# A change to a kernel

A Trainium2 kernel in Tile for eight cores. Each change is traced through the code before it is run; then its result is given, and at the end why.

## The reference

~~~python
import numpy as np
import jax
import jax.numpy as jnp
def _softmax(x, axis=-1):
    return jax.nn.softmax(x, axis=axis)
def _gelu(x):
    return jax.nn.gelu(x, approximate=True)
def _silu(x):
    return jax.nn.silu(x)
def _sigmoid(x):
    return jax.nn.sigmoid(x)
def _layernorm(x, axis=-1, eps=1e-05):
    m = jnp.mean(x, axis=axis, keepdims=True)
    v = jnp.var(x, axis=axis, keepdims=True)
    return (x - m) / jnp.sqrt(v + eps)
def _scatter_add(tgt, idx, src, axis=0):
    return tgt.at[idx].add(src)
def _segment_sum(src, seg, n):
    return jax.ops.segment_sum(src, seg, n)
kernel_name = 'mk_adj_resnorm_d1_adj_r2_d9d0b1'
def setup_float32(seed: int=0):
    np.random.seed(seed)
    _w = jnp.asarray
    def _rec_inputs():
        import jax
        import jax.numpy as jnp
        _gk = jax.random.key(0)
        x = -0.0005207 + 1.001 * jax.random.normal(jax.random.fold_in(_gk, 1), (8192, 128), jnp.float32)
        _a = jax.random.bernoulli(jax.random.fold_in(_gk, 2), 0.000488281, (8192, 8192))
        _a = jnp.logical_or(_a, jnp.swapaxes(_a, -1, -2))
        _a = jnp.logical_or(_a, jnp.eye(8192, dtype=bool))
        _af = _a.astype(jnp.float32)
        adj = _af
        return (x, adj)
    x, adj = _rec_inputs()
    def _L0_gnn_setup():
        import jax, jax.numpy as jnp
        import numpy as np
        NEG_INF = -9000000000000000.0
        NEG_SLOPE = 0.2
        key = jax.random.key(0)
        k1, k2, k3, k4 = jax.random.split(key, 4)
        N, d_in, d_out = (4096, 128, 128)
        x = jax.random.normal(k1, (N, d_in), dtype=jnp.float32)
        adj = jax.random.randint(k2, (N, N), 0, 2).astype(jnp.float32)
        W = jax.random.normal(k3, (d_in, d_out), dtype=jnp.float32) * (1.0 / np.sqrt(d_in))
        a = jax.random.normal(k4, (2 * d_out,), dtype=jnp.float32) * (1.0 / np.sqrt(2 * d_out))
        return {'x': x, 'adj': adj, 'W': W, 'a': a}
    _L0_gnn_all = _L0_gnn_setup()
    _L0_gnn_in = {k: v for k, v in _L0_gnn_all.items() if k in ('W', 'a')}
    del _L0_gnn_all
    return {'x': x, 'adj': adj, 'L0_gnn_W': _L0_gnn_in['W'], 'L0_gnn_a': _L0_gnn_in['a']}
def reference_float32(x, adj, L0_gnn_W, L0_gnn_a):
    import jax
    import jax.numpy as jnp
    def _L0_gnn_ref(x, adj, W, a):
        import jax, jax.numpy as jnp
        import numpy as np
        NEG_INF = -9000000000000000.0
        NEG_SLOPE = 0.2
        d_out = W.shape[1]
        Wh = x @ W
        e_src = Wh @ a[:d_out]
        e_dst = Wh @ a[d_out:]
        e = jax.nn.leaky_relu(e_src[:, None] + e_dst[None, :], NEG_SLOPE)
        N = Wh.shape[0]
        mask = (adj > 0) | jnp.eye(N, dtype=bool)
        e = jnp.where(mask, e, NEG_INF)
        alpha = jax.nn.softmax(e, axis=1)
        h = alpha @ Wh
        return h
    x = _layernorm(x + _L0_gnn_ref(x, adj, L0_gnn_W, L0_gnn_a), axis=-1)
    return x
_drawn_inputs = setup_float32
def setup_float32(seed=0):
    import zlib
    import numpy as np
    out = dict(_drawn_inputs(seed))
    spreads = {}
    factors = {}
    for name, (base, spread) in spreads.items():
        noise = np.random.default_rng([zlib.crc32(name.encode()), seed]).standard_normal(out[name].shape)
        drawn = base * np.exp(spread * noise) if base else spread * noise
        out[name] = jnp.asarray(drawn.astype(out[name].dtype))
    for name, factor in factors.items():
        out[name] = (out[name] * factor).astype(out[name].dtype)
    return out
def setup_inputs():
    return {k: jnp.asarray(v).astype(jnp.bfloat16) for k, v in setup_float32(0).items()}
def reference(**inputs):
    out = reference_float32(**{k: v.astype(jnp.float32) for k, v in inputs.items()})
    return jax.tree.map(lambda v: v.astype(jnp.bfloat16), out)
~~~

## The kernel

This version passes the check below.

~~~python
from concourse import bass, mybir
from concourse.libnrt import PhysicalAddress, get_dma_mask_from_physical, logical_to_physical_core_id
BF = mybir.dt.bfloat16
F32 = mybir.dt.float32
Alu = mybir.AluOpType
Act = mybir.ActivationFunctionType
AX = mybir.AxisListType
ENG = mybir.EngineType
D = 128
R = 1024
RT = R // 128
U = 32
NP = 4
PC = 2
NO = RT // PC
LIM = 40.0
LOGK = -40.0
TCLIP = 100.0
SMIN = -LIM - 0.625
def input_shard_spec():
    return {"adj": (("core_a", "core_b", "hbm"), None), "x": (("core_a", "core_b", "hbm"), None)}
def kernel(tc, ins, outs):
    nc = tc.nc
    x, adj, W, a = ins["x"], ins["adj"], ins["L0_gnn_W"], ins["L0_gnn_a"]
    out = outs[0]
    SYNC = mybir.DependencyInfo(mybir.DependencyClass.Sync, mybir.DependencyReason.DATA)
    LAG = 4
    order, nb = [], 0
    for c in range(16):
        order.append((0, c))
        if c not in (4, 7, 10, 13):
            order.append((1, nb))
            nb += 1
    order += [(1, c) for c in range(nb, 16)]
    batches = [[u, u + 1] for u in range(0, 32, 2)]
    POOL_UNITS = {1, 4, 6, 9, 11, 14, 16, 18, 21, 23, 25}
    NBUF = 13
    with (
        tc.sbuf_pool(name="const", bufs=1) as cp,
        tc.sbuf_pool(name="adjp", bufs=NBUF) as ap_,
        tc.sbuf_pool(name="work", bufs=3) as wp,
        tc.psum_pool(name="psum", bufs=1) as pp,
        tc.manual_schedule(),
    ):
        def const(name, shape, dtype=F32):
            return cp.tile(shape, dtype, name=name)
        x_own = const("x_own", [128, RT, D], BF)
        w_sb = const("w_sb", [128, D], BF)
        a_sb = const("a_sb", [128, 2, D], BF)
        ident = const("ident", [128, 128], BF)
        ident_f = const("ident_f", [128, 128])
        zero = const("zero", [128, 512], BF)
        eps = const("eps", [128, 1])
        ones = const("ones", [128, 1], BF)
        smin = const("smin", [128, 2])
        logk = const("logk", [128, 1])
        prod = const("prod", [128, 2, D])
        wa = const("wa", [128, 2])
        wa4 = const("wa4", [128, 4], BF)
        wlo = const("wlo", [128, 2])
        wsb = const("wsb", [128, 2, 128], BF)
        wmean = const("wmean", [128, 1])
        wc = const("wc", [128, D], BF)
        xT = [const(f"xT{al}", [128, 2, 64, 4], BF) for al in range(2)]
        xTn = [xT[n // 4][:].rearrange("d h q t -> d (h q t)")[:, n % 4 * 128:n % 4 * 128 + 128] for n in range(RT)]
        xTo = [xT[al][:].rearrange("d h q t -> d t (h q)") for al in range(2)]
        xw_own = [const(f"xw_own{k}", [128, 2, D], BF) for k in range(NP)]
        xw = const("xw", [128, NP, 8, 2, D], BF)
        c_own = const("c_own", [128, RT])
        bt = const("bt", [128, 8, 2, RT])
        b_col, tcol = bt[:, :, 0, :], bt[:, :, 1, :]
        bt_own = const("bt_own", [128, 2, RT])
        bo, t_own = bt_own[:, 0, :], bt_own[:, 1, :]
        s_own = const("s_own", [128, RT])
        ts0 = const("ts0", [128, RT, 4])
        rb = const("rb", [128, 2, 2, 256], BF)
        adjd = const("adjd", [128, RT], BF)
        ro = const("ro", [128, RT])
        wo = const("wo", [128, RT])
        nod = const("nod", [128, RT])
        dfix = const("dfix", [128, RT])
        dg = const("dg", [128, RT, 128], BF)
        rec = const("rec", [128, D + 1])
        every = const("every", [128, 8, RT, D], BF)
        y_all = const("y_all", [128, RT, D], BF)
        xc = const("xc", [128, RT, D])
        xs = const("xs", [128, RT])
        xm = const("xm", [128, RT])
        zs = const("zs", [128, RT, 2, 64])
        v = const("v", [128, RT, D])
        s_cl = [zs[:, 0:4].rearrange("p t h q -> p (t h q)"), v[:, 0:4].rearrange("p t d -> p (t d)")]
        vj = const("vj", [128, PC, D], BF)
        ss = const("ss", [128, RT])
        tclip = const("tclip", [128, RT])
        sq = const("sq", [128, 8, RT])
        okp = const("okp", [128, 1])
        okb = const("okb", [128, 1], BF)
        cnt = const("cnt", [1, 1], mybir.dt.int32)
        rstd = const("rstd", [128, RT])
        rs = const("rs", [128, RT])
        nc.sync.dma_start(out=x_own[:].rearrange("p (a t) d -> p a t d", a=2), in_=x[:, :].rearrange("(a p t) d -> p a t d", a=2, t=4))
        nc.scalar.dma_start(out=w_sb[:], in_=W[:, :])
        nc.sync.dma_start(out=a_sb[:], in_=a[:].rearrange("(o k d) -> o k d", o=1, k=2).to_broadcast([128, 2, D]))
        adj_v = adj[:, :].rearrange("(a p t) (r k j) -> p a t k r j", a=2, t=4, r=8, k=NP)
        adj_t = []
        def load_adj(after=None, part=None):
            u = len(adj_t) - (part == 1)
            if part != 1:
                adj_t.append(ap_.tile([128, 4, 2, 256], BF, name="at"))
            at = adj_t[u]
            al, c = order[u]
            k, r = c // 4, c % 4 * 2
            i = slice(0, 2) if part is None else slice(part, part + 1)
            ld = nc.sync.dma_start(out=at[:, :, i], in_=adj_v[:, al, :, k, r:r + 2, :][:, :, i])
            if after is not None:
                tc.add_manual_dep(ld.ins, after.ins.name, SYNC, reason="behind the exchange")
        for _ in range(2):
            load_adj()
        load_adj(part=0)
        pid = nc.sync.partition_id()
        nc.gpsimd.memset(ident[:], 1.0)
        nc.gpsimd.affine_select(out=ident[:], in_=ident[:], pattern=[[-1, 128]], compare_op=Alu.is_equal,
                                fill=0.0, base=0, channel_multiplier=1)
        nc.vector.memset(zero[:], 0.0)
        nc.vector.memset(logk[:], LOGK)
        nc.vector.memset(smin[:, 0:1], -SMIN)
        nc.vector.memset(smin[:, 1:2], LOGK - 0.8 * SMIN)
        nc.vector.memset(eps[:], 1e-5)
        nc.vector.memset(ones[:], 1.0)
        nc.vector.tensor_copy(ident_f[:], ident[:])
        y_every = nc.dram_tensor("y_every", [128, 8, RT * D], BF)
        ccm = tc.collective(replica_groups=[list(range(8))], shared_outs=[bt[:], xw[:], every[:], y_every[:]], sems=2 + NP + NO)
        cc = ccm.__enter__()
        PT = [pp.tile([128, 2, 1024], BF, name=f"pt{i}") for i in range(3)]
        def pt_bf(i):
            return PT[i % 3][:].rearrange("p h (e t q) -> p h e t q", e=4, t=4)
        def pt_f32(i):
            return PT[i % 3][:].bitcast(F32)
        zT = [pp.tile([128, 512], F32, name=f"zT{al}") for al in range(2)]
        sc = zT[1][:, 256:256 + RT * 4].rearrange("p (n k) -> p n k", k=4)
        for _ in range(6):
            nc.tensor.matmul(zT[1][:, :], zero[:, 0:128], zero[:], start=True, stop=True)
        nc.vector.tensor_tensor(prod[:], a_sb[:], w_sb[:].rearrange("p (o d) -> p o d", o=1).to_broadcast([128, 2, D]),
                                Alu.mult)
        nc.vector.tensor_reduce(out=wa[:], in_=prod[:], axis=AX.X, op=Alu.add)
        ptx = [PT[h][:].rearrange("p a (k r) -> p a k r", r=128) for h in range(2)]
        for h in range(2):
            for k in range(4):
                nc.tensor.transpose(ptx[h][:, 0, k, :], x_own[:, h * 4 + k, :], ident[:])
        nc.scalar.activation(vj[:, 0, :], w_sb[:], Act.Copy, accum_out=wmean[:])
        nc.vector.tensor_copy(xTo[0], ptx[0][:, 0, 0:4])
        nc.scalar.copy(xTo[1], ptx[1][:, 0, 0:4])
        nc.gpsimd.tensor_copy(wa4[:, 0:2], wa[:])
        nc.gpsimd.tensor_tensor(wlo[:], wa[:], wa4[:, 0:2], Alu.subtract)
        nc.gpsimd.tensor_copy(wa4[:, 2:4], wlo[:])
        nc.scalar.mul(wmean[:], wmean[:], -1.0 / D)
        nc.scalar.activation(wc[:], w_sb[:], Act.Identity, bias=wmean[:])
        for n in range(RT):
            nc.tensor.matmul(sc[:, n, :], xTn[n], wa4[:], start=True, stop=True)
        for k in range(2):
            nc.vector.tensor_scalar(wsb[:, k, :], zero[:, 0:128], wa4[:, 2 * k:2 * k + 1], None, Alu.add)
        nc.vector.tensor_copy(ts0[:], sc)
        t_inst = nc.vector.tensor_tensor(t_own, ts0[:, :, 1], ts0[:, :, 3], Alu.add)
        nc.vector.tensor_scalar(tclip[:], t_own, TCLIP, -TCLIP, Alu.min, Alu.max)
        nc.scalar.activation(bo, tclip[:], Act.Exp, bias=logk[:], scale=0.8)
        nc.scalar.activation(c_own[:], tclip[:], Act.Exp, scale=0.2)
        pw = pt_f32(0).rearrange("p a (n d) -> p a n d", d=D)
        sbc = [zT[0][:], pt_f32(2)[:, 0, :]]
        def pw_of(n):
            return zT[1][:, n * 128:(n + 1) * 128] if n < 2 else pw[:, n // 4, n % 4, :]
        def mm_xw(n):
            nc.tensor.matmul(pw_of(n), xTn[n], wc[:], start=True, stop=True)
        mm_xw(0)
        mm_xw(1)
        for al in range(2):
            for h in range(2):
                for k in range(2):
                    nc.tensor.matmul(sbc[al][:, h * 256:(h + 1) * 256], wsb[:, k, :],
                                     xT[al][:, h].rearrange("d q t -> d t q"),
                                     start=k == 0, stop=k == 1)
        for n in range(2, RT):
            mm_xw(n)
        def evac_xw(k, engine):
            c = c_own[:, 2 * k:2 * k + 2]
            if k == 1:
                pass
            elif engine is nc.vector:
                nc.vector.tensor_copy(xw_own[k][:, :, D - 1], c)
            else:
                nc.scalar.copy(xw_own[k][:, :, D - 1], c)
            for e in range(2):
                n = 2 * k + e
                src, dst = pw_of(n)[:, 0:D - 1], xw_own[k][:, e, 0:D - 1]
                if engine is nc.vector:
                    last = nc.vector.tensor_scalar(dst, src, c[:, e:e + 1], None, Alu.mult)
                else:
                    last = nc.scalar.activation(dst, src, Act.Copy, scale=c[:, e:e + 1])
            return last
        nc.scalar.activation(s_cl[0], sbc[0], Act.Relu, bias=smin[:, 0:1])
        e_inst = evac_xw(0, nc.vector)
        nc.vector.tensor_scalar(s_cl[1], sbc[1], SMIN, None, Alu.max)
        inc = cc.remote_dma_broadcast_einops(
            bt[:].rearrange("p r i n -> p r (i n)"), bt_own[:].rearrange("p i n -> p (i n)"), remote_sem=cc.sems[0],
            repeat="R p f -> S p R f")
        def send_xw(k):
            inc = cc.remote_dma_broadcast_einops(
                xw[:, k].rearrange("p r e d -> p r (e d)"), xw_own[k][:].rearrange("p n d -> p (n d)"),
                remote_sem=cc.sems[1 + k], repeat="R p f -> S p R f")
            cc.wait_inc(cc.sems[1 + k], inc, acquire=[xw[:, k]])
        send_xw(0)
        cc.wait_inc(cc.sems[0], inc, acquire=[bt[:]])
        for al in range(2):
            rba = rb[:, al].rearrange("p h f -> p (h f)")
            nc.scalar.activation(rba, s_cl[al], Act.Exp, bias=(smin[:, 1:2], logk[:])[al], scale=-0.8)
        for k in range(1, NP):
            evac_xw(k, nc.scalar)
        nc.gpsimd.tensor_copy(rec[:, 0:D - 1], ident_f[:, 0:D - 1])
        nc.gpsimd.tensor_scalar(rec[:, D - 1:D], ident_f[:, D - 1:D], 1.0, None, Alu.subtract)
        nc.gpsimd.tensor_copy(rec[:, D:D + 1], ident_f[:, D - 1:D])
        def scores():
            nc.vector.tensor_tensor(s_own[:], ts0[:, :, 0], ts0[:, :, 2], Alu.add)
            nc.vector.tensor_scalar(wo[:], s_own[:], SMIN, None, Alu.max)
        def diagonal():
            nc.vector.tensor_scalar(nod[:], adjd[:], 0.0, None, Alu.is_le)
            nc.vector.tensor_tensor(wo[:], bo, ro[:], Alu.max)
            nc.vector.tensor_tensor(dfix[:], wo[:], nod[:], Alu.mult)
        def in_range():
            nc.vector.tensor_tensor(sq[:], tcol, tcol, Alu.mult)
            nc.vector.tensor_scalar(sq[:], sq[:], LIM * LIM, None, Alu.is_le)
            nc.vector.tensor_reduce(out=okp[:], in_=sq[:], axis=AX.XY, op=Alu.min)
            nc.vector.tensor_copy(okb[:], okp[:])
        def diag_matrix(n):
            nc.scalar.activation(dg[:, n, :], ident[:], Act.Copy, scale=dfix[:, n:n + 1])
        def row_sum(t):
            nc.scalar.activation(xc[:, t, :], x_own[:, t, :], Act.Copy, accum_out=xs[:, t:t + 1])
        def center(t):
            nc.scalar.activation(xc[:, t, :], x_own[:, t, :], Act.Identity, bias=xm[:, t:t + 1])
        vjobs = {2: scores, 6: diagonal, 12: in_range}
        sjobs = {3: [lambda: [row_sum(t) for t in range(3)]],
                 4: [lambda: nc.scalar.activation(ro[:], wo[:], Act.Exp, bias=logk[:], scale=-0.8), lambda: [row_sum(t) for t in range(3, 5)]],
                 5: [lambda: [row_sum(t) for t in range(5, 8)]],
                 6: [lambda: nc.scalar.mul(xm[:], xs[:], -1.0 / D), lambda: [center(t) for t in range(2)]],
                 7: [lambda: [diag_matrix(n) for n in range(4)]], 8: [lambda: [diag_matrix(n) for n in range(4, 8)]],
                 9: [lambda: [center(t) for t in range(2, 5)]], 10: [lambda: [center(t) for t in range(5, 8)]]}
        pts, pTs, gts = {}, {}, {}
        def tile_of(c, e):
            return c // 4, c % 4 * 2 + e // 2, e % 2
        def stage_tr(u):
            at = adj_t[u]
            pt = pt_bf(u + 1)
            for e in range(4):
                for t in range(4):
                    for h in range(2):
                        q = slice(h * 64, (h + 1) * 64)
                        nc.tensor.transpose(pt[:, h, e, t, :], at[q, t, e // 2, e % 2 * 128:e % 2 * 128 + 128], ident[q, q])
            pts[u] = pt
        def stage_g(u):
            al, c = order[u]
            if al:
                return
            gt = wp.tile([128, 2, 2, 4, 256], BF, name="gt", bufs=7)
            gts[c] = gt
            for e in range(4):
                k, r, e2 = tile_of(c, e)
                n = 2 * k + e2
                nc.vector.tensor_scalar(gt[:, :, :, e, :].rearrange("p a h f -> p (a h) f"),
                                        rb[:].rearrange("p a h f -> p (a h) f"), b_col[:, r, n:n + 1], None, Alu.max)
        def stage_ew(u):
            al, c = order[u]
            pT = wp.tile([128, 2, 4, 256], BF, name="pT", bufs=7)
            g = gts[c][:, al].rearrange("p h e r -> p (h e r)")
            f = lambda ap: ap.rearrange("p h e r -> p (h e r)")
            pin = pts[u].rearrange("p h e t q -> p (h e t q)")
            if u in POOL_UNITS:
                av = wp.tile([128, 2048], BF, name="av", bufs=2)
                nc.scalar.activation(av[:], pin, Act.Sign)
                last = nc.gpsimd.tensor_tensor(f(pT[:]), av[:], g, Alu.mult)
            else:
                last = nc.vector.tensor_tensor(f(pT[:]), pin, g, Alu.min)
            pTs[u] = pT
            return last
        done = [0, 0]
        def stage_mm(u, part=None):
            al, c = order[u]
            for e in range(4):
                k, r, e2 = tile_of(c, e)
                w = 256 if part is None else 128
                p = pTs[u][:, :, e, w * (part or 0):w * (part or 0) + w].rearrange("p h (t q) -> p t h q", q=64)
                nc.tensor.matmul(zT[al][:, 2 * w * (part or 0):2 * w * (part or 0) + 2 * w], xw[:, k, r, e2, :], p,
                                 start=(not done[al] and e == 0), stop=(part is not None or done[al] == (15, 13)[al] and e == 3), skip_group_check=part is not None)
            if part == 0:
                return
            done[al] += 1
            if done[al] == 12:
                for n in range(4 * al, 4 * al + 4):
                    h, q0 = n % 4 // 2, n % 2 * 32
                    z = zT[al][:].rearrange("d (t h q) -> d t h q", h=2, q=64)
                    nc.tensor.matmul(
                        z[:, :, h, q0:q0 + 32], xw_own[n // 2][:, n % 2, :], dg[:, n, :].rearrange("k (q t) -> k t q", t=4),
                        start=False, stop=False, skip_group_check=True)
        out_v = out[:, :].rearrange("(r a p t) d -> p a r t d", r=8, a=2, t=4)
        def evac_z(t0, n):
            al, f = t0 // 4, t0 % 4 * 128
            for i, copy in enumerate((nc.scalar.copy, nc.vector.tensor_copy)):
                t = t0 + i * n // 2
                c = f + i * n * 64
                copy(zs[:, t:t + n // 2].rearrange("p t h q -> p (t h q)"), zT[al][:, c:c + n * 64])
        def project(t0, n, slot):
            ph = pt_f32(slot).rearrange("p a (b d) -> p (a b) d", d=1024 // n)
            for k in range(n):
                nc.tensor.matmul(ph[:, k, 0:D + 1], zs[:, t0 + k, :, :].rearrange("p h q -> p (h q)"), rec[:], start=True, stop=True)
            return ph
        def residual(t0, n, ph):
            nc.vector.reciprocal(rs[:, t0:t0 + n], ph[:, :, D])
            for k in range(n):
                t = t0 + k
                nc.vector.scalar_tensor_tensor(v[:, t, :], ph[:, k, 0:D], rs[:, t:t + 1], xc[:, t, :], Alu.mult, Alu.add)
                nc.scalar.activation(vj[:, k % PC, :], v[:, t, :], Act.Square, accum_out=ss[:, t:t + 1])
            ts_ = slice(t0, t0 + n)
            nc.scalar.activation(rstd[:, ts_], ss[:, ts_], Act.Sqrt, bias=eps[:], scale=1.0 / D)
        def finish(t0, n, engine):
            ts_ = slice(t0, t0 + n)
            nc.vector.reciprocal(rstd[:, ts_], rstd[:, ts_])
            for t in range(t0, t0 + n):
                engine.tensor_scalar(y_all[:, t, :], v[:, t, :], rstd[:, t:t + 1], None, Alu.mult)
        def to_rank0(cs):
            for arm in tc.SwitchCoreId([ENG.Pool, ENG.SP]):
                rank = arm.logical % 8
                first = arm.logical - rank
                node = arm.node_id_4
                dst = logical_to_physical_core_id(first, node)
                for c in cs:
                    ts_ = slice(c * PC, (c + 1) * PC)
                    al, t0 = c * PC // 4, c * PC % 4
                    sem = cc.sems[1 + NP + c]
                    if rank:
                        pa = PhysicalAddress.from_phys(dst, node_id=node)
                        cc.remote_dma(every[:, rank, ts_, :], y_all[:, ts_, :], remote_sem=sem, pid=pa.pnc, routing_id=pa.rid,
                                      dma_engine_mask=get_dma_mask_from_physical(int(arm) % 128, dst))
                    else:
                        inc = sum(bin(get_dma_mask_from_physical(logical_to_physical_core_id(first + r, node), dst)).count("1")
                                  for r in range(1, 8))
                        cc.wait_inc(sem, inc, acquire=[every[:, 1:8, ts_, :]])
                        nc.sync.dma_start(out=out_v[:, al, 0, t0:t0 + PC, :], in_=y_all[:, ts_, :])
                        nc.sync.dma_start(out=out_v[:, al, 1:8, t0:t0 + PC, :], in_=every[:, 1:8, ts_, :])
        load_adj(after=t_inst, part=1)
        done_units = []
        sched = {}
        for b, us in enumerate(batches):
            for u in us:
                sched.setdefault(b + (1 if u not in POOL_UNITS else 3), []).append(u)
        stage_g(0)
        stage_g(1)
        for b in range(len(batches) + 1):
            us = batches[b] if b < len(batches) else []
            for u in us:
                stage_tr(u)
                if b == 0:
                    for _ in range((3, 9)[u]):
                        nc.tensor.matmul(zT[1][:], zero[:, 0:128], zero[:], start=True, stop=True)
            ew = sorted(us, key=lambda u: u not in POOL_UNITS)
            for u in ew:
                if u not in POOL_UNITS:
                    stage_ew(u)
            for u in ew:
                if u in POOL_UNITS:
                    stage_ew(u)
            if b in vjobs:
                vjobs[b]()
            for u in batches[b + 1] if b + 1 < len(batches) else []:
                stage_g(u)
            if b in (0, 4, 7):
                if b == 0:
                    nc.vector.tensor_copy(xw_own[1][:, :, D - 1], c_own[:, 2:4])
                send_xw({0: 1, 4: 2, 7: 3}[b])
            while len(adj_t) < min(U, [8, 9, 12, 14, 16][b] if b < 5 else U, len(done_units) + 2 + NBUF):
                load_adj()
            if b == 2:
                nc.sync.dma_start(
                    out=adjd[:], in_=adj[:, :].flatten()[bass.ds(pid * R, R, 8 * R + 1)].rearrange("(n p) -> p n", n=RT))
            done_units.extend(us)
            if b == 13:
                nc.scalar.activation(rs[:, 0:1], eps[:], Act.Sqrt)
            for job in sjobs.get(b, []):
                job()
            if us and us[-1] == U - 1:
                ph = project(0, 4, 0)
                cn = pt_f32(0)[0:1, 0, 200:201]
                nc.tensor.matmul(cn, okb[:], ones[:], start=True, stop=True)
                nc.vector.tensor_copy(cnt[:], cn)
                residual(0, 4, ph)
            for u in sched.get(b, []):
                if u < U - 2:
                    stage_mm(u)
                if done[0] == 16 and u == 26:
                    evac_z(0, 4)
        last = [U - 2, U - 1]
        for u in last:
            stage_mm(u, 0)
        evac_z(4, 2)
        for u in last:
            stage_mm(u, 1)
        ph2 = project(4, 2, 1)
        finish(0, 4, nc.gpsimd)
        to_rank0([0, 1])
        residual(4, 2, ph2)
        evac_z(6, 2)
        ph3 = project(6, 2, 2)
        finish(4, 2, nc.vector)
        to_rank0([2])
        residual(6, 2, ph3)
        finish(6, 2, nc.vector)
        to_rank0([3])
        safe = nc.values_load(cnt[0:1, 0:1], min_val=0, max_val=128)
        with tc.If(safe < 128):
            def flat(dtype):
                at = ap_.tile([128, 4, 2, 256], BF, name="at")
                return at[:].rearrange("p t r c -> p (t r c)").bitcast(dtype)[:, 0:1024]
            small = const("small", [128, 16])
            mx = const("mx", [128, 8])
            t_row = nc.dram_tensor("t_row", [8 * R], F32)
            for r in range(8):
                nc.gpsimd.dma_start(out=t_row[r * R:(r + 1) * R].rearrange("(n p) -> p n", p=128), in_=tcol[:, r, :])
            def chunk(n, ch):
                at, tr, pen = flat(BF), flat(F32), flat(F32)
                nc.gpsimd.dma_start(out=at, in_=adj[n * 128:(n + 1) * 128, ch * R:(ch + 1) * R])
                nc.gpsimd.dma_start(out=tr, in_=t_row[ch * R:(ch + 1) * R].rearrange("(o c) -> o c", o=1).to_broadcast([128, R]))
                nc.vector.tensor_scalar(pen, at, 0.0, -1e30, Alu.is_le, Alu.mult)
                return tr, pen
            def lrelu(dst, src):
                nc.vector.scalar_tensor_tensor(dst, src, 0.2, src, Alu.mult, Alu.max)
            for n in range(RT):
                s, t = s_own[:, n:n + 1], t_own[:, n:n + 1]
                neg_m, wd, u0, u1 = (small[:, i:i + 1] for i in range(4))
                for ch in range(8):
                    tr, pen = chunk(n, ch)
                    nc.vector.tensor_tensor(pen, pen, tr, Alu.add)
                    nc.vector.tensor_reduce(out=mx[:, ch:ch + 1], in_=pen, axis=AX.X, op=Alu.max)
                nc.vector.tensor_reduce(out=u0, in_=mx[:], axis=AX.X, op=Alu.max)
                nc.vector.tensor_tensor(u0, u0, t, Alu.max)
                nc.vector.tensor_tensor(u0, u0, s, Alu.add)
                lrelu(u1, u0)
                nc.vector.tensor_scalar(neg_m, u1, -1.0, None, Alu.mult)
                zf = zT[0]
                for ch in range(8):
                    tr, pen = chunk(n, ch)
                    z, l, p = flat(F32), flat(F32), flat(BF)
                    nc.vector.tensor_scalar(z, tr, s, None, Alu.add)
                    lrelu(l, z)
                    nc.vector.tensor_scalar(z, tr, TCLIP, -TCLIP, Alu.min, Alu.max)
                    nc.vector.scalar_tensor_tensor(l, z, -0.2, l, Alu.mult, Alu.add)
                    nc.vector.tensor_tensor(l, l, pen, Alu.add)
                    nc.scalar.activation(p, l, Act.Exp, bias=neg_m)
                    pt = PT[ch % 3][:].rearrange("p a (i r) -> p a i r", r=128)
                    for i in range(RT):
                        nc.tensor.transpose(pt[:, 0, i, :], p[:, i * 128:(i + 1) * 128], ident[:])
                    pTf = flat(BF)
                    nc.vector.tensor_copy(pTf, pt[:, 0].rearrange("p i r -> p (i r)"))
                    for i in range(RT):
                        nc.tensor.matmul(zf[:, 0:D], pTf[:, i * 128:(i + 1) * 128], xw[:, i // 2, ch, i % 2, :],
                                         start=ch == 0 and i == 0, stop=False)
                nc.vector.tensor_tensor(u0, s, t, Alu.add)
                lrelu(u1, u0)
                nc.vector.scalar_tensor_tensor(u1, tclip[:, n:n + 1], -0.2, u1, Alu.mult, Alu.add)
                nc.scalar.activation(wd, u1, Act.Exp, bias=neg_m)
                nc.vector.tensor_tensor(wd, wd, nod[:, n:n + 1], Alu.mult)
                nc.vector.tensor_scalar(dg[:, n, :], ident[:], wd, None, Alu.mult)
                nc.tensor.matmul(zf[:, 0:D], dg[:, n, :], xw_own[n // 2][:, n % 2, :], start=False, stop=True)
                h, xr = flat(F32)[:, 0:D], flat(BF)[:, 0:D]
                nc.gpsimd.dma_start(out=xr, in_=x[n * 128:(n + 1) * 128, :])
                nc.vector.reciprocal(u0, zf[:, D - 1:D])
                nc.vector.tensor_scalar(h[:, 0:D - 1], zf[:, 0:D - 1], u0, None, Alu.mult)
                nc.vector.tensor_reduce(out=u1, in_=h[:, 0:D - 1], axis=AX.X, op=Alu.add)
                nc.vector.tensor_scalar(h[:, D - 1:D], u1, -1.0, None, Alu.mult)
                nc.vector.tensor_tensor(h, h, xr, Alu.add)
                nc.vector.tensor_reduce(out=u0, in_=h, axis=AX.X, op=Alu.add)
                nc.vector.tensor_scalar(u0, u0, -1.0 / D, None, Alu.mult)
                nc.vector.tensor_scalar(h, h, u0, None, Alu.add)
                sqh = flat(F32)[:, 0:D]
                nc.vector.tensor_tensor(sqh, h, h, Alu.mult)
                nc.vector.tensor_reduce(out=u0, in_=sqh, axis=AX.X, op=Alu.add)
                nc.scalar.activation(u1, u0, Act.Sqrt, bias=eps[:], scale=1.0 / D)
                nc.vector.reciprocal(u0, u1)
                nc.vector.tensor_scalar(y_all[:, n, :], h, u0, None, Alu.mult)
            inc = cc.remote_dma_broadcast_einops(
                y_every[:], y_all[:].rearrange("p n d -> p (n d)"), remote_sem=cc.sems[1 + NP + NO], repeat="R p f -> S p R f")
            cc.wait_inc(cc.sems[1 + NP + NO], inc, acquire=[y_every[:]])
            nc.gpsimd.dma_start(out=out[:, :].rearrange("(r n p) d -> p r n d", r=8, p=128),
                              in_=y_every[:].rearrange("p r (n d) -> p r n d", n=RT))
        ccm.__exit__(None, None, None)
~~~

## The check

Each version is built for the chip and then run in the instruction-level simulator with its race detector on. The run must end, and the outputs must be finite and agree with the reference within bounds. A version can fail by a data race, a semaphore race, a deadlock, NaN or inf, wrong values, a read of memory that it has not written, or a refusal by the build. The simulator fills memory that was never written with NaN and refuses most reads of bytes that still belong to an earlier tile. Tile gives a tile its slot at its first write; tiles of one tag take their slots in the order in which the code first writes them, while other ready work may be reordered; a deadlock over slots is found when the kernel is built. The race detector takes semaphore waits and drains, with what follows from them, as order. Queue order serves between TensorE's matmuls and transposes, except in the row-tile case below; on another engine it does not order a compute instruction's write after an earlier compute instruction's read, whatever the distance. It also counts as data races, when nothing orders them, two engines on one PSUM bank and 32-partition quadrant, reads included; two matmuls from different row tiles of one tiling mode into one bank and quadrant; and two Pool instructions in which different Q7 cores both read or both write the same 16 partitions, the cores being counted from each operand's start partition. A wait on an engine's compute instruction covers its earlier compute instructions. Most reads of SBUF or PSUM bytes last written under another tensor's name are refused, padding included.

## Change 1, to the kernel above

~~~diff
--- before.py
+++ after.py
@@ -28,7 +28,7 @@
     order, nb = [], 0
     for c in range(16):
         order.append((0, c))
-        if c not in (4, 7, 10, 13):
+        if c not in (10, 12, 14):
             order.append((1, nb))
             nb += 1
     order += [(1, c) for c in range(nb, 16)]
~~~

### Trace

1. The diff has one hunk. The skip tuple in the loop that builds `order` goes from `(4, 7, 10, 13)` to `(10, 12, 14)`. It changes which (al, c) each unit u stands for. That reaches the `adj_v` slices, `gts[c]` (tag gt, 7 slots), the `zT[al]` accumulation, the `xw[:, k, r, e2]` index, the `done` counts, and every place that tests a literal u.

2. Old list by hand: units 0–7 are pairs c=0..3. Then (0,4)=8, (0,5)=9, (1,4)=10, and so on up to (0,13)=23, (0,14)=24, (1,10)=25, (0,15)=26, (1,11)=27, and (1,12..15)=28..31. The last al=0 unit is 26.

3. New list: c=0..9 give (0,c)=2c and (1,c)=2c+1, units 0–19. Then (0,10)=20, (0,11)=21, (1,10)=22, (0,12)=23, (0,13)=24, (1,11)=25, (0,14)=26, (0,15)=27, (1,12)=28, (1,13)=29, (1,14)=30, (1,15)=31. The length is 16+13+3 = 32, matching `U`, and each (al, c) occurs once. The last al=0 unit is now 27.

4. Do the gt slots still suffice? `stage_g` acts only for al=0, and (1,c) always follows (0,c), so `gts[c]` exists before use. The greatest lag is at (0,15)=27 with (1,12) still to come: c=12..15 are live, 4 tiles of 7. Looking one batch ahead adds at most one or two. No slot cycle arises. Tags at, pT and av go by u alone, so their rotation stays as it was.

5. Are the xw chunks received before use? k=2 begins with c=8, unit 16, batch 8, multiplied at b=9 or later; `send_xw(2)` with its `wait_inc` is traced at b=4. k=3 begins with c=12, unit 23, batch 11; its send is at b=7. k=1 begins with unit 8, batch 4, after the send at b=0. These reads come after their acquires.

6. The PSUM flags: `start` falls on the first matmul per al (unit 0, and the first al=1 unit multiplied), within the unchanged first eight units. `stop` for al=0 falls at `done[0] == 15`, and for al=1 at 13, with units 30 and 31 (both al=1) following in parts. The totals are 16 and 14+2, so the groups count out. The diagonal matmuls at `done[al] == 12` come after the `diag_matrix` jobs of b=7 and 8, since the twelfth al=0 unit is (0,11) or later.

7. Now the literal u: `if done[0] == 16 and u == 26: evac_z(0, 4)`. In `sched`, non-pool units of batch b go to b+1 and pool units to b+3. Unit 23 (batch 11, pool) goes to 14, 24 to 13, 25 to 15, and 26 and 27 (batch 13) to 14. So `sched[14]` is [23, 26, 27].

8. Run b=14. Earlier al=0 units number 14 less the one at 23: c=0..11 and 13, so `done[0]` is 13. After 23, (0,12), it is 14. After 26, (0,14), it is 15; the test `done[0] == 16` is false. After 27, (0,15), it is 16, but `u == 26` is false. Later trips have no u equal to 26. Hence `evac_z(0, 4)` is never called. In the old list, 26 was (0,15) and made the count 16 on that very trip.

9. Does any other line fill `zs[:, 0:4]`? The tail calls `evac_z(4, 2)` and `evac_z(6, 2)` only. At b=15 `project(0, 4, 0)` reads `zs[:, t0 + k, :, :]` for t=0..3. Those bytes were written earlier through `s_cl[0]`, a view of the same tensor `zs`, by `nc.scalar.activation(s_cl[0], sbc[0], Act.Relu, ...)`. The name matches and the bytes are initialized, so no uninitialized or foreign read is raised; Tile orders the read behind that write.

10. Are the values finite? `s_cl[0]` holds relu(s + 40.625), near 40, alike on all partitions. Column D of the product is that number, so `reciprocal` is about 1/40. Columns 0..126 become 1 and column 127 becomes about -127, added to `xc`. The layernorm over such rows is finite and far from the reference for half of each core's rows. `cnt` comes from tcol, untouched, so the fallback does not overwrite the result.

11. Weighing: slots, waits and PSUM groups close; the lost evacuation is certain on every schedule and raises no earlier alarm. The forecast is finite but wrong values in tiles 0–3 of each core.

Verdict before the run: it gives wrong values (chance of passing: 2 in 100).

### Result

The version gave wrong values.

~~~text
AssertionError: relative error 9.610998e-01 > 2e-2
assert 0.9610997878200402 < 0.02
~~~

## Trying a fix

Step 8 found it: the new skip tuple makes (0,15) unit 27, so `u == 26` never meets `done[0] == 16` and `evac_z(0, 4)` is not traced. Tiles 0 to 3 are projected from stale `zs`, hence relative error 9.610998e-01 against the 2e-2 bound; the evacuation must follow the sixteenth al=0 unit.

~~~diff
--- before.py
+++ after.py
@@ -393,5 +393,5 @@
                 if u < U - 2:
                     stage_mm(u)
-                if done[0] == 16 and u == 26:
+                if done[0] == 16 and order[u][0] == 0:
                     evac_z(0, 4)
         last = [U - 2, U - 1]
~~~

Only the al=0 unit that brings the count to 16 meets the test, here unit 27 at b=14. So `evac_z(0, 4)` is traced once, after the matmul with `stop` and before `project(0, 4, 0)` at b=15. Later al=1 units cannot repeat it. The new order stays within 7 gt slots, and units 30 and 31 remain al=1 for the tail. The remaining risk is a race in the `evac_z(0, 4)` that change 1 did not trace. Chance of passing: 94 in 100.

The patched version passed the check.

The pass confirms that nothing else in the new order trips the check; the patched version was not run on a chip. The patch cures the fault and adds no order: `evac_z(0, 4)` again follows the sixteenth al=0 multiply, and the new skip tuple stays whole. It gives up nothing. The tail and `stop` still assume fourteen al=1 units before the last two, so another tuple may need those lines mended.

## Why change 1 failed

The guard asks for two things at once: the count of al=0 units complete, and a fixed unit number. It holds only while the sixteenth al=0 unit is multiplied no later than unit 26. The order list, with the batch offsets that `sched` gives each unit, kept that true before the change, and nothing in the code tied the literal to it. This is program logic, settled by the code: a chip would execute the same instructions and give wrong output too (not run).

The trace in hindsight. The forecast was right. Step 8 decided it, and steps 3 and 7 supplied the unit numbers and `sched[14]` on which it rests. The result bears out step 9: the missing writer raised no memory refusal. It also fits step 10, by whose arithmetic half the rows are almost uncorrelated with the reference; if the error is taken as a norm over the whole output, that gives a value a little under 1. The patched version changed only the guard and passed, which bears out steps 4 to 6 as well: slots, chunks and flag totals hold in the new order.

To carry over. When an edit renumbers a work list, look up every literal index tested elsewhere and replay the counters at that index; a guard such as `done[0] == 16 and u == 26` can silently drop its body while an earlier view of the same buffer keeps stale, finite data.
